# A change to a kernel

A Trainium2 kernel in raw Bass. Each change is traced through the code before it is run; then its result is given, and at the end why.

## The inputs

From the reference program:

~~~python
kernel_name = 'mk_gnn_ffn_d1_gnn_r8_4ca9d3'
~~~

The reference program's inputs, by name, type and shape:

~~~text
x: float32 [6250, 256]
src: int32 [206250]
dst: int32 [206250]
edge_type_16: int32 [206250]
L0_gnn_Wf: float32 [16, 256, 256]
L0_gnn_Wb: float32 [16, 256, 256]
L0_gnn_loop_weight: float32 [256, 256]
L0_gnn_forward_bias: float32 [256]
L0_gnn_backward_bias: float32 [256]
L0_gnn_self_bias: float32 [256]
L0_ffn_attention_mask: float32 [8, 1, 1, 512]
L0_ffn_wr: float32 [256, 1]
L0_ffn_br: float32 [1]
L0_ffn_w1: float32 [256, 1024]
L0_ffn_b1: float32 [1024]
L0_ffn_w2: float32 [1024, 256]
L0_ffn_b2: float32 [256]
~~~

## The kernel

This version passes the check below. Parts that the changes do not touch are left out, as marked.

~~~python
from contextlib import ExitStack
import numpy as np
import concourse.bass as bass
from concourse import mybir
F32 = mybir.dt.float32
BF16 = mybir.dt.bfloat16
I32 = mybir.dt.int32
ALU = mybir.AluOpType
ACT = mybir.ActivationFunctionType
AX = mybir.AxisListType
P = 128
TOP = 0x40000000
# ... lines 13 to 21 left out
def gnn_ffn_kernel(nc, x, src, dst, etype, wf, wb, loop_w, fwd_bias, bwd_bias, self_bias,
                   wr, br, w1, b1, w2, b2, table_f, table_b, x_self, out):
    N, D = x.shape
    E = src.shape[0]
    R = wf.shape[0]
    H = w1.shape[1]
    NB = -(-N // P)
    LAST = N - (NB - 1) * P
    KC = D // P
    HC = H // P
    PAD_ROW = N * R
    EP = 125
    EC = E // EP
    PADS = P - 1
    PASSES = NB
    KEYS = 107 * 16
    K_TOP = max(1, N // 2) - 1
    assert EP * EC == E and EC + PADS <= LANE and N <= 1 << 13 and D == 256
    assert NB % 7 == 0 and NB % 4 == 1
    assert PASSES * TILES * P >= E + NB * PADS and KEYS >= (PASSES + 1) * TILES
    SENTINEL = TOP | (NB << 24) | PAD_ROW
    PB = R * D // 512
    PARTS = 21
    ROW_STAGES = LANE_BITS * (LANE_BITS + 1) // 2 + 1
    ROW_PASSES = 10
    MERGE_PASSES = 4
    SPLIT = ROW_PASSES + 7 * MERGE_PASSES
    RING = 22
    SELF_AT = 6
# ... lines 51 to 56 stand in the diff
            return ctx.enter_context(nc.sbuf_tensor(name, shape, dt))
        def pb(name, shape, dt=F32):
            return ctx.enter_context(nc.psum_tensor(name, shape, dt))
        def sem(name):
            return ctx.enter_context(nc.semaphore(name))
        h_mem = sb("h_mem", [P, NB * D])
        h = h_mem[:, :].rearrange("p (b d) -> p b d", d=D)
        acc_mem = sb("acc_mem", [P, NB * (D + 1)])
        acc = acc_mem[:, :].rearrange("p (b c) -> p b c", c=D + 1)
        skeys = acc_mem[:, 0:2 * LANE].rearrange("p (a f) -> p a f", a=2)
        skeys_i = skeys.bitcast(I32)
        HELD_AT = NB - 3 * LANE // D
        held = h_mem[:, HELD_AT * D:NB * D].rearrange("p (a f) -> p a f", a=3)
        assert RING % 2 == 0 and SPLIT % 2 == 0 and RING + 2 <= HELD_AT <= SPLIT + 2
        work = [acc_mem[:, (2 + a) * LANE:(3 + a) * LANE] for a in range(2)]
        work_i = [w.bitcast(I32) for w in work]
        typ_i = acc_mem[:, 4 * LANE:4 * LANE + EC].bitcast(I32)
        xt2 = acc_mem[:, 0:NB * KC * P].rearrange("p (b c n) -> p b c n", b=NB, c=KC)
        w_mem = sb("w_mem", [P, KC * R * D])
        wrel = w_mem[:, :].rearrange("p (c r o) -> p c r o", c=KC, r=R)
        w1_sb = w_mem[:, 0:KC * H].rearrange("p (c m) -> p c m", c=KC)
        w2_sb = w_mem[:, KC * H:KC * H + HC * D].rearrange("p (c o) -> p c o", c=HC)
        g_mem = sb("g_mem", [P, HALF * (D + 1)])
        grow = g_mem[:, :].rearrange("p (s c) -> p s c", c=D + 1)
        hot_hi = g_mem[:, 0:HIST * 8].bitcast(BF16).rearrange("p (a c v) -> p a c v", a=2, v=8)
        oh_mem = sb("oh_mem", [P, 2 * HALF * P])
        onehot = oh_mem[:, :].rearrange("p (a s n) -> p a s n", a=2, s=HALF)
        hot_lo = oh_mem[:, 0:HIST * 8].bitcast(BF16).rearrange("p (a c v) -> p a c v", a=2, v=8)
        hid = oh_mem[:, 0:HC * 512].rearrange("p (c n) -> p c n", c=HC)
        stage = sb("stage", [P, 2, R * D // 2])
        keys = sb("keys", [P, PASSES * TILES + KEYS], I32)
        ends_i = [keys[:, a * EC:(a + 1) * EC] for a in range(2)]
        loop_sb = sb("loop_sb", [P, KC, D])
        ident = sb("ident", [P, P])
        iota_f = sb("iota_f", [P, P])
        xh = sb("xh", [P, 2, D])
        xts = sb("xts", [P, 2, KC, P])
        bias_bc = sb("bias_bc", [P, 4, D])
        first_at = [4 * LANE + EC]
        def first(size):
            first_at[0] += size
            return acc_mem[:, first_at[0] - size:first_at[0]]
# ... lines 99 to 106 left out
        sgn3 = sb("sgn3", [P, 3, 8])
        small_i = sb("small_i", [P, 16], I32)
        sgn = sb("sgn", [P, 8])
        sgn2 = sb("sgn2", [P, 8])
        padn = sb("padn", [P, 4])
        stats = stage[:, 1, 0:NB * 6].rearrange("p (b c) -> p b c", c=6)
        mv = sb("mv", [P, NB, 2])
        mneg = sb("mneg", [P, NB])
        rstd = sb("rstd", [P, NB])
        lt = sb("lt", [P, NB])
        rows_i = sb("rows_i", [P, 2, HALF + 3], I32)
        loc_i = sb("loc_i", [P, 2, HALF + 3], I32)
        loc_f = sb("loc_f", [P, 2, HALF + 3])
        pad_f = sb("pad_f", [P, 2, HALF + 3])
        blk_i = sb("blk_i", [1, 2, HALF + 3], I32)
        late_at = [0]
        def late(*shape):
            size = int(np.prod(shape))
            at = g_mem[:, late_at[0]:late_at[0] + size]
# ... lines 126 to 132 stand in the diff
        cmp_f = stage[:, 0, 0:WAYS * NB].rearrange("p (w b) -> p w b", w=WAYS)
        cnt_f = late(2, WAYS)
        steps_f = late(WAYS + 1)
        thr = sb("thr", [P, 4])
        tie = late(4, NB)
        wr_sb = sb("wr_sb", [P, KC])
        b1_sb = sb("b1_sb", [P, HC])
# ... lines 140 to 146 stand in the diff
        ring = bank[0:4]
        pj = bank[4:6]
        ps_t = bank[6]
        ps_s = bank[7]
        names = ("x_in edges_in bias_in wf_in wb_in loop_in ffn_in const_ready dve_chain stats_ready "
# ... lines 152 to 158 stand in the diff
        stage_free = [sem("stage_free_lo"), sem("stage_free_hi")]
        gathered = [sem(f"gathered{n}") for n in range(HALF)]
        out_done = [sem("out_done0"), sem("out_done1")]
        block = ctx.enter_context(nc.Block())
        @block.sync
        def _(sp):
            for a in range(2):
                sp.sem_inc(stage_free[a], 1)
            sp.sem_inc(S["ring_in"], 16)
# ... lines 168 to 172 left out
            for c in range(KC):
                sp.dma_start(wrel[:, c], wf[:, c * P:(c + 1) * P, :].rearrange("r p o -> p r o")).then_inc(S["wf_in"], 16)
            sp.dma_start(typ_i[0:EP, :], etype.rearrange("(p c) -> p c", c=EC)).then_inc(S["edges_in"], 16)
            for c in range(KC):
                sp.dma_start(loop_sb[:, c], loop_w[c * P:(c + 1) * P, :]).then_inc(S["loop_in"], 16)
                sp.dma_start(wr_sb[:, c:c + 1], wr[c * P:(c + 1) * P, :]).then_inc(S["bias_in"], 16)
            for n, b in enumerate((fwd_bias, bwd_bias, self_bias, b2)):
                sp.dma_start(bias_bc[:, n, :], b.rearrange("(a d) -> a d", a=1).broadcast_to([P, D])).then_inc(S["bias_in"], 16)
            sp.dma_start(b1_sb[:, :], b1.rearrange("(c p) -> p c", p=P), allow_slow_non_contiguous=True).then_inc(S["bias_in"], 16)
            sp.dma_start(br_sb[:, :], br.rearrange("(a d) -> a d", a=1).broadcast_to([P, 1])).then_inc(S["bias_in"], 16)
            def turn_ring(i, slot, following):
                at = h[:, RING + slot, :]
                sp.wait_ge(S["h_ready"], 2 * i + 3)
                sp.dma_start(x_self[bass.ds(i * P, P), :], at).then_inc(S["ring_out"], 16)
                if following:
                    sp.wait_ge(S["ring_out"], (i - RING + 1) * 16)
                    sp.dma_start(at, x[bass.ds((i + 2) * P, P), :]).then_inc(S["ring_in"], 16)
            def restore(start, stop):
                sp.dma_start(h[:, start:stop, :], x_self[start * P:stop * P, :].rearrange("(b p) d -> p b d", p=P)).then_inc(S["restored"], 16)
            def store_block(table, i, n, between=None):
                t = table.rearrange("(b p r) d -> b p (r d)", p=P, r=R)
                for a in range(2):
                    sp.wait_ge(S["proj_out"], n * PB + (a + 1) * (PB // 2) + 2)
                    sp.dma_start(t[bass.ds(i, 1), :, a * (R * D // 2):(a + 1) * (R * D // 2)].rearrange("a p f -> (a p) f"),
                                 stage[:, a, :]).then_inc(stored[a], 16)
                    sp.wait_ge(stored[a], (n + 1) * 16)
                    sp.sem_inc(stage_free[a], 1)
                    if a == 0 and between is not None:
                        between()
            with sp.Fori(0, NB) as i:
                store_block(table_f, i, i)
            sp.wait_ge(S["proj_done"], NB * PB)
            for c in range(KC):
                sp.dma_start(wrel[:, c], wb[:, c * P:(c + 1) * P, :].rearrange("r p o -> p r o")).then_inc(S["wb_in"], 16)
            with sp.Fori(0, RING) as i:
                store_block(table_b, i, i + NB)
            with sp.Fori(RING // 2, SPLIT // 2) as j:
# ... lines 210 to 217 left out
            sp.wait_ge(S["ring_out"], (SPLIT + 2 - RING) * 16)
            restore(RING, RING + 2)
            restore(SPLIT, SPLIT + 2)
            with sp.Fori(SPLIT + 2, NB) as i:
# ... lines 222 to 225 left out
            with sp.Fori(0, (NB - 1) // 2) as i:
                for a in range(2):
                    sp.wait_ge(S["fin_ready"], 2 * i + a + 2)
                    sp.dma_start(out[bass.ds(i * 2 * P + a * P, P), :], h[:, bass.ds(2 * i + a, 1), :].rearrange("p a d -> p (a d)")).then_inc(out_done[a], 16)
            sp.wait_ge(S["fin_ready"], NB + 1)
# ... lines 231 to 234 left out
        def _(pool):
# ... lines 236 to 249 left out
            g.memset(grow[:, :, D:D + 1], 1.0).then_inc(S["pool_const"], 1)
            def gather(table, i):
                for t in range(TILES):
# ... lines 253 to 256 left out
                    pool.sem_inc(S["gather_go"], 1)
                    g.indirect_dma_start(grow[:, s, 0:D], None, table,
                                         bass.IndirectOffsetOnAxis(rows_i[:, half, s:s + 1], 0)).then_inc(gathered[s], 16)
# ... lines 260 to 262 left out
            with pool.Fori(0, PASSES) as i:
# ... lines 264 to 266 left out
            with pool.Fori(PASSES, 2 * PASSES) as i:
                gather(table_b, i)
            pool.wait_ge(S["mm_done"], 2 * PASSES * TILES + HALF)
            g.memset(ones[:, :], 1.0).then_inc(S["pool_const"], 1)
            pool.wait_ge(S["pool_const"], 12)
            g.affine_select(out=tri[:, :], in_=ones[:, :], compare_op=ALU.is_gt, fill=0.0,
                            base=0, pattern=[[1, P]], channel_multiplier=-1).then_inc(S["pool_const"], 1)
        @block.scalar
        def _(act):
            a_ = nc.scalar
# ... lines 277 to 282 stand in the diff
                a_.activation(xh[:, 0, :], h[:, bass.ds(i if at is None else at, 1), :].rearrange("p a d -> p (a d)"), ACT.Identity,
                              bias=mneg[:, bass.ds(i, 1)]).then_inc(S["xh_part"], 1)
                act.wait_ge(S["xh_part"], n + 1)
                a_.activation(xh[:, 1, :], xh[:, 0, :], ACT.Copy, scale=rstd[:, bass.ds(i, 1)]).then_inc(S["xh_ready"], 1)
            def copy_turned(n, odd):
                act.wait_ge(S["turned"], n + 2)
                a_.activation(xts[:, odd, :, :].rearrange("p c n -> p (c n)"), ps_t[:, odd * KC * P:(odd + 1) * KC * P],
                              ACT.Copy).then_inc(S["xt_ready"], 1)
            def one_hots(i, half):
                act.wait_ge(S["half_ready"], 2 * i + half + 1)
                for s in range(HALF):
                    a_.activation(onehot[:, half, s, :], iota_f[:, :], ACT.Abs, bias=loc_f[:, half, s:s + 1]).then_inc(S["hot_parts"], 1)
                act.wait_ge(S["hot_parts"], (2 * i + half + 1) * HALF)
                both = onehot[:, half, :, :].rearrange("p s n -> p (s n)")
                a_.activation(both, both, ACT.Relu, scale=-1.0, bias=1.0).then_inc(S["onehots_ready"], 1)
            def project_out(n, following, odd, i=None, at=None):
                if following is not None:
                    norm_block(following, n + 1, at)
                for k in range(PB):
                    half, at = k // (PB // 2), k % (PB // 2) * 512
                    if k == TURN_AT and following is not None:
                        copy_turned(n + 1, 1 - odd)
# ... lines 305 to 307 left out
                    a_.activation(stage[:, half, at:at + 512], pj[k % 2][:, :], ACT.Copy).then_inc(S["proj_out"], 1)
                    if i is not None and k == 4:
                        one_hots(i + 1, 0)
                if i is not None:
                    one_hots(i + 1, 1)
            def project_pairs(start, stop, base):
                with act.Fori(start // 2, stop // 2) as j:
                    for a in range(2):
                        project_out(2 * j + a + base, 2 * j + a + 1, (a + base) % 2, 2 * j + a if base else None)
            norm_block(0, 0)
            copy_turned(0, 0)
# ... lines 319 to 323 left out
            def project_ring(i, a):
                act.wait_ge(S["ring_in"], (i + 1 - RING) * 16)
                project_out(i + NB, i + 1, (a + NB) % 2, i, RING + 1 - a)
            with act.Fori(RING // 2, SPLIT // 2) as j:
                for a in range(2):
                    project_ring(2 * j + a, a)
            project_ring(SPLIT, 0)
            act.wait_ge(S["x_in"], 64)
# ... lines 332 to 364 stand in the diff
            act.wait_ge(S["y_done"], NB - 1)
            hidden(NB // 4, P)
        @block.vector
        def _(dve):
            v = nc.vector
            links = [0]
            for name in ("h_ready", "fin_ready"):
                dve.sem_inc(S[name], 1)
            def link(*ins):
                for x_ in ins:
                    links[0] += 1
                    x_.then_inc(S["dve_chain"], 1)
                dve.wait_ge(S["dve_chain"], links[0])
            dve.wait_ge(S["pool_const"], 10)
            link(v.memset(skeys[:, :, :], bits_as_float(SENTINEL)),
                 v.tensor_copy(iota_f[:, :], iota_i[:, :]))
# ... lines 381 to 383 left out
            def step(*ins):
                for x_ in ins:
                    local[0] += 1
                    x_.then_inc(S["loop_chain"], 1)
                dve.wait_ge(S["loop_chain"], local[0])
            def end_steps():
                local[0] = 0
                dve.sem_clear(S["loop_chain"])
            def finish_statistics(mean, var, neg, inv_std, t):
                step(v.tensor_scalar(neg, mean, -1.0, None, ALU.mult),
                     v.tensor_scalar(var, var, 1.0, EPS, ALU.mult, ALU.add))
                step(v.tensor_scalar(t.bitcast(I32), var.bitcast(I32), 1, None, ALU.logical_shift_right))
                step(v.tensor_scalar(inv_std.bitcast(I32), t.bitcast(I32), -1.0, float(0x5F3759DF), ALU.mult, ALU.add))
                for _ in range(3):
                    step(v.tensor_tensor(t, inv_std, inv_std, ALU.mult))
                    step(v.tensor_tensor(t, t, var, ALU.mult))
                    step(v.tensor_scalar(t, t, -0.5, 1.5, ALU.mult, ALU.add))
                    step(v.tensor_tensor(inv_std, inv_std, t, ALU.mult))
# ... lines 402 to 404 left out
            link(v.tensor_copy(inv[:, :], mv[:, :, 1]))
            finish_statistics(mv[:, :, 0], inv[:, :], mneg[:, :], rstd[:, :], lt[:, :])
            end_steps()
            v.tensor_copy(padn[:, 3:4], iota_f[:, 0:1]).then_inc(S["stats_ready"], 1)
            link(*[v.tensor_scalar(small_i[:, 8 + b:9 + b], small_i[:, b:b + 1], b, 1,
                                   ALU.logical_shift_right, ALU.bitwise_and) for b in range(7)])
            link(v.tensor_scalar(sgn[:, 0:7], small_i[:, 8:15], -2.0, 1.0, ALU.mult, ALU.add))
            link(v.tensor_tensor(sgn2[:, 1:7], sgn[:, 0:6], sgn[:, 1:7], ALU.mult))
# ... lines 413 to 416 left out
            link(v.tensor_copy(padn[:, 0:2], small_i[:, 8:10]),
                 v.tensor_copy(iota_f[:, :], hist_s[:, :].bitcast(I32)),
                 v.tensor_copy(sel_lo, hist_c[:, :].bitcast(I32)))
            link(v.tensor_scalar(blkmask, iota_f[:, :], padn[:, 0:1], None, ALU.is_equal),
                 v.tensor_scalar(sel_hi, iota_f[:, 0:64], padn[:, 1:2], None, ALU.is_equal),
                 v.tensor_scalar(sel_lo, sel_lo, padn[:, 1:2], None, ALU.is_equal))
            link(v.tensor_copy(iota_f[:, :], iota_i[:, :]))
            dve.wait_ge(S["edges_in"], 48)
            W = HIST - 6
            for d in range(2):
# ... lines 427 to 429 left out
                for c in range(EC // W):
# ... lines 431 to 433 left out
                    for digit, hot in ((0, hot_hi), (1, hot_lo)):
                        v.tensor_tensor(hot[0:EP, n % 2, 0:W, :],
                                        work_i[digit][0:EP, c * W:(c + 1) * W].unsqueeze(2).broadcast_to([EP, W, 8]),
                                        iota_f[0:EP, 0:8].unsqueeze(1).broadcast_to([EP, W, 8]),
                                        ALU.is_equal).then_inc(S["hot_ready"], 1)
                dve.wait_ge(S["hot_ready"], 2 * (d + 1) * (EC // W))
            for d in range(2):
                dve.wait_ge(S["hist_chunk"], 2 * (EC // W))
                v.tensor_tensor(hist_s[:, :], bank[d][:, 0:P], blkmask, ALU.mult).then_inc(S["hist_masked"], 1)
                dve.wait_ge(S["hist_sum"], d + 1)
                v.tensor_tensor(hist_c[:, :], bank[2][:, 0:64], sel_lo, ALU.mult).then_inc(S["hist_picked"], 1)
                dve.wait_ge(S["hist_total"], d + 1)
                link(v.tensor_scalar(small_i[0:64, 8:9], bank[3][0:64, 0:1], -1.0, None, ALU.mult))
                link(v.tensor_scalar(small_i[0:64, 9:10], small_i[0:64, 8:9], P - 1, None, ALU.bitwise_and))
                link(v.tensor_copy(padn[0:64, 0:1], small_i[0:64, 9:10]))
                link(v.tensor_scalar(small_i[0:64, 10:11], small_i[0:64, 0:1], 24, TOP, ALU.logical_shift_left, ALU.bitwise_or))
                link(v.tensor_tensor(hist_s[0:64, :].bitcast(I32), pad_i[0:64, :],
                                     small_i[0:64, 10:11].broadcast_to([64, P]), ALU.bitwise_or),
                     v.tensor_scalar(work[0][0:64, 0:P], iota_f[0:64, :], padn[0:64, 0:1], None, ALU.is_lt))
# ... lines 453 to 542 left out
            def only_from(c, least, step):
# ... lines 544 to 549 left out
                with dve.Else():
                    if now[2] % 2 != was[2] % 2:
                        v.tensor_copy(now[0], was[0]).then_inc(done, now[1] - was[1])
                    else:
                        dve.sem_inc(done, now[1] - was[1])
            def merge_half(c, part, half, lanes):
# ... lines 556 to 576 left out
                elif part == 2:
                    only_from(c, 5, lambda: (quadrants(1), negate(sgn3[:, 2, bass.ds(c, 1)])))
# ... lines 579 to 584 left out
            with dve.Fori(0, 7) as c:
# ... lines 586 to 589 left out
            def copy_keys(d, q, source):
                dve.wait_ge(S["keys_out"], 4 * d + q + 1)
                to = keys[:, d * PASSES * TILES:d * PASSES * TILES + KEYS].rearrange("p (r c) -> p c r", c=16)
                v.tensor_copy(to[:, 4 * q:4 * q + 4, :],
                              source[:, :].bitcast(I32).rearrange("p (c r) -> p c r", c=4)[:, :, 0:KEYS // 16]).then_inc(S["keys_copied"], 1)
            for q in range(4):
                copy_keys(0, q, bank[q])
            dve.wait_ge(S["keys_copied"], 4)
            def stage_half(i, half, wait):
                kt = keys[:, bass.ds(i * TILES + half * HALF, HALF)]
                v.tensor_scalar(rows_i[:, half, 0:HALF], kt, (1 << ROW_BITS) - 1, None, ALU.bitwise_and).then_inc(S["cmp_ready"], 1)
                v.tensor_scalar(loc_i[:, half, 0:HALF], kt, ROW_BITS, P - 1, ALU.logical_shift_right, ALU.bitwise_and).then_inc(S["cmp_ready"], 1)
                v.tensor_scalar(blk_i[0:1, half, 0:HALF], kt[0:1, :], 24, 63,
                                ALU.logical_shift_right, ALU.bitwise_and).then_inc(S["cmp_ready"], 1)
                dve.wait_ge(S["cmp_ready"], wait + 3)
                v.tensor_scalar(pad_f[:, half, 0:HALF], rows_i[:, half, 0:HALF], float(PAD_ROW), -1000.0,
                                ALU.is_ge, ALU.mult).then_inc(S["cmp_ready"], 1)
                v.tensor_scalar(blk_i[0:1, half, 0:HALF], blk_i[0:1, half, 0:HALF], float(NB - 1), None, ALU.min).then_inc(S["cmp_ready"], 1)
                dve.wait_ge(S["cmp_ready"], wait + 5)
# ... lines 609 to 611 left out
            dve.wait_ge(S["turned"], NB + 2)
            link(v.tensor_copy(held[:, 0, :], skeys[:, 1, :]))
            link(v.memset(acc_mem[:, :], 0.0))
            dve.sem_inc(S["added"], 4)
            def load_blocks(i, half):
                dve.wait_ge(S["half_ready"], 2 * i + half + 1)
                dve.sem_inc(S["blocks_go"], 1)
                _, blocks = nc.values_load_multi_w_load_instructions(
                    blk_i[0:1, half, 0:HALF], engines=(mybir.EngineType.DVE,), min_val=0, max_val=NB - 1,
                    skip_runtime_bounds_check_because="the block is masked to six bits and clamped to the last one")
                return blocks
            def add_tile(i, t, blk):
                dve.wait_ge(S["mm_done"], TILES * i + t + HALF + 1)
                dve.wait_ge(S["added"], TILES * i + t + 4)
                to = acc[:, bass.ds(blk, 1), :].rearrange("p a c -> p (a c)")
                v.tensor_tensor(to, ring[t % 4][:, 0:D + 1], to, ALU.add).then_inc(S["added"], 1)
            def self_loop(i, at):
                hb = h[:, bass.ds(at, 1), :].rearrange("p a d -> p (a d)")
                dve.wait_ge(S["self_done"], i + 1)
                v.scalar_tensor_tensor(out=hb, in0=ps_s[:, 0:D], scalar=2.0, in1=hb, op0=ALU.mult, op1=ALU.add).then_inc(S["h_ready"], 1)
                dve.wait_ge(S["h_ready"], 2 * i + 2)
                v.tensor_tensor(hb, hb, bias_bc[:, 2, :], ALU.add).then_inc(S["h_ready"], 1)
            def add_tiles(i, between=None, at=None):
                for half in range(2):
                    blocks = load_blocks(i, half)
                    for s in range(HALF):
                        t = half * HALF + s
                        add_tile(i, t, blocks[s])
                        if between is not None:
                            between(t)
                        if t == SELF_AT and at is not None:
                            self_loop(i, at)
                    stage_half(i + 1, half, 10 * (i + 1) + 5 * half)
            dve.wait_ge(S["bias_in"], (KC + 6) * 16)
            bufs = [held[:, 1, :], held[:, 2, :]]
            for i in range(ROW_PASSES):
# ... lines 648 to 651 left out
                add_tiles(i, sort_rows, i)
            def merge_passes(start, stop, ringed):
                with dve.Fori(start, stop) as c:
                    for a in range(MERGE_PASSES):
# ... lines 656 to 660 left out
                        add_tiles(i, merge, RING + a % 2 if ringed else i)
# ... lines 662 to 664 left out
            for q in range(4):
                copy_keys(1, q, ps_t)
            dve.wait_ge(S["keys_copied"], 8)
            v.memset(h[:, NB - 1, :], 0.0).then_inc(S["held_free"], 1)
            for a in range(2):
                add_tiles(SPLIT + a, None, RING + a)
            with dve.Fori(SPLIT + 2, PASSES) as i:
                add_tiles(i, None, i)
            def fold_scales(d):
# ... lines 674 to 702 stand in the diff
                finish_statistics(mv[:, 0:CHUNK, 0], lt[:, 0:CHUNK], mneg[:, bass.ds(c * CHUNK, CHUNK)],
                                  rstd[:, bass.ds(c * CHUNK, CHUNK)], lt[:, CHUNK:2 * CHUNK])
                end_steps()
                v.tensor_copy(padn[:, 3:4], iota_f[:, 0:1]).then_inc(S["stats_ready"], 1)
            dve.wait_ge(S["wt_done"], NB)
            link(v.tensor_scalar(wts[:, :], ps_s[:, 0:NB], br_sb[:, 0:1], None, ALU.add))
            link(v.tensor_scalar(wts[:, :], wts[:, :], 0.0, None, ALU.add))
            wt_i = wts[:, :].bitcast(I32)
            link(v.tensor_scalar(key_i[:, 0, :], wt_i, 31, None, ALU.arith_shift_right))
# ... lines 712 to 716 left out
            link(v.tensor_scalar(key_f[:, 0, NB - 1:NB], key_f[:, 0, NB - 1:NB], 1.0, None, ALU.add))
            link(v.tensor_scalar(thr[:, 2:3], small_i[:, 0:1], float(LAST), None, ALU.is_lt))
            link(v.tensor_scalar(key_f[:, 0, NB - 1:NB], key_f[:, 0, NB - 1:NB], thr[:, 2:3], -1.0, ALU.mult, ALU.add))
            link(v.tensor_scalar(steps_f[:, 0:WAYS], iota_f[:, 1:WAYS + 1], 1.0, None, ALU.mult))
            rounds = 0
            for phase in range(2):
                if phase == 1:
                    link(v.tensor_scalar(tie[:, 0, :], key_f[:, 0, :], thr[:, 0:1], None, ALU.is_equal),
                         v.tensor_scalar(tie[:, 1, :], key_f[:, 0, :], thr[:, 0:1], 65537.0, ALU.is_gt, ALU.mult),
                         v.tensor_scalar(tie[:, 2, :], key_f[:, 1, :], 1.0, None, ALU.add))
                    link(v.tensor_tensor(tie[:, 0, :], tie[:, 0, :], tie[:, 2, :], ALU.mult))
                    link(v.tensor_tensor(tie[:, 0, :], tie[:, 0, :], tie[:, 1, :], ALU.add))
                    link(v.tensor_scalar(key_f[:, 0, :], tie[:, 0, :], -1.0, None, ALU.add))
                link(v.memset(thr[:, 0:1], 0.0))
                for step in (4096.0, 256.0, 16.0, 1.0):
                    link(v.tensor_scalar(cnt_f[:, 0, :], steps_f[:, 0:WAYS], step, thr[:, 0:1], ALU.mult, ALU.add))
                    link(v.tensor_tensor(cmp_f, key_f[:, 0, :].unsqueeze(1).broadcast_to([P, WAYS, NB]),
                                         cnt_f[:, 0, :].unsqueeze(2).broadcast_to([P, WAYS, NB]), ALU.is_ge))
                    v.tensor_reduce(cnt_f[:, 1, :], cmp_f, AX.X, ALU.add).then_inc(S["wt_ready"], 1)
                    rounds += 1
                    dve.wait_ge(S["cnt_done"], rounds)
                    link(v.tensor_scalar(cnt_f[:, 1, :], ps_t[:, 0:WAYS], float(K_TOP), step, ALU.is_ge, ALU.mult))
                    link(v.tensor_reduce(thr[:, 1:2], cnt_f[:, 1, :], AX.X, ALU.add))
                    link(v.tensor_tensor(thr[:, 0:1], thr[:, 0:1], thr[:, 1:2], ALU.add))
            link(v.tensor_scalar(tie[:, 0, :], key_f[:, 0, :], thr[:, 0:1], None, ALU.is_gt))
            v.tensor_scalar(tie[:, 1, :], key_f[:, 0, :], thr[:, 0:1], None, ALU.is_equal).then_inc(S["wt_ready"], 1)
            rounds += 1
            dve.wait_ge(S["cnt_done"], rounds)
            link(v.tensor_reduce(thr[:, 1:2], ps_t[:, 0:NB], AX.X, ALU.add),
                 v.tensor_copy(tie[:, 2, :], ps_t[:, NB:2 * NB]),
                 v.memset(key_f[:, 1, :], 0.0))
            link(v.tensor_scalar(thr[:, 1:2], thr[:, 1:2], -1.0, float(K_TOP), ALU.mult, ALU.add),
                 v.tensor_tensor_scan(tie[:, 3, :], tie[:, 2, :], key_f[:, 1, :], 0.0, ALU.add, ALU.add))
            link(v.tensor_tensor(tie[:, 3, :], tie[:, 3, :], tie[:, 2, :], ALU.subtract))
            link(v.tensor_tensor(tie[:, 3, :], tie[:, 3, :], ps_t[:, 2 * NB:3 * NB], ALU.add))
            link(v.tensor_scalar(tie[:, 3, :], tie[:, 3, :], thr[:, 1:2], None, ALU.is_lt))
# ... lines 753 to 778 stand in the diff
            pe.sem_inc(S["mm_done"], HALF)
            pe.sem_inc(S["turned"], 1)
            def count_chunk(n):
                d, c, W = n // 5, n % 5, HIST // 16
                pe.wait_ge(S["hot_ready"], 2 * n + 2)
                for k in range(W):
                    last = te.matmul(bank[d][:, 0:P], hot_hi[0:EP, n % 2, 16 * k:16 * k + 16, :].rearrange("p c v -> p (c v)"),
                                     hot_lo[0:EP, n % 2, 16 * k:16 * k + 16, :].rearrange("p c v -> p (c v)"),
                                     start=c == 0 and k == 0, stop=c == 4 and k == W - 1)
                last.then_inc(S["hist_chunk"], 1)
            def pick_counts(n):
                d = n // 2
                if n % 2 == 0:
                    pe.wait_ge(S["hist_masked"], d + 1)
                    te.matmul(bank[2][:, 0:64], hist_s[:, :], sel_hi, start=True, stop=True).then_inc(S["hist_sum"], 1)
                else:
                    pe.wait_ge(S["hist_picked"], d + 1)
                    te.matmul(bank[3][0:64, 0:1], hist_c[:, :], one, start=True, stop=True).then_inc(S["hist_total"], 1)
            def turn_block(n, odd):
                pe.wait_ge(S["xh_ready"], n + 1)
                for c in range(KC):
                    at = (odd * KC + c) * P
                    last = te.transpose(ps_t[:, at:at + P], xh[:, 1, c * P:(c + 1) * P], ident[:, :])
                last.then_inc(S["turned"], 1)
            def project_bank(n, k, odd):
                pe.wait_ge(S["proj_out"], PB * n + k + 1)
                for c in range(KC):
                    last = te.matmul(pj[k % 2][:, :], xts[:, odd, c, :], wrel[:, c, 2 * k:2 * k + 2, :].rearrange("p r o -> p (r o)"),
                                     start=c == 0, stop=c == KC - 1)
                last.then_inc(S["proj_done"], 1)
            def project(n, odd, between=None):
                pe.wait_ge(S["xt_ready"], n + 2)
                for k in range(PB):
                    if k == TURN_AT:
                        turn_block(n + 1, 1 - odd)
                    project_bank(n, k, odd)
                    if between is not None:
                        between(k)
            pe.wait_ge(S["pool_const"], 10)
            turn_block(0, 0)
            pe.wait_ge(S["wf_in"], KC * 16)
# ... lines 820 to 826 left out
            with pe.Fori(3, (NB - 1) // 2) as j:
# ... lines 828 to 830 left out
            def turn_keys(d, lanes, q, to):
                for c in range(4):
                    at = (4 * q + c) * P
                    last = te.transpose(to[:, c * P:(c + 1) * P], lanes[:, at:at + P], ident[:, :])
                last.then_inc(S["keys_out"], 1)
            pe.wait_ge(S["sorted_ready"], 1)
            for q in range(4):
                turn_keys(0, skeys[:, 0, :], q, bank[q])
            def sum_tile(i, t):
# ... lines 840 to 844 left out
                te.matmul(ring[t % 4][:, 0:D + 1], onehot[:, half, s, :], grow[:, s, :], start=True, stop=True).then_inc(S["mm_done"], 1)
            pe.wait_ge(S["wb_in"], KC * 16)
            pe.wait_ge(S["loop_in"], KC * 16)
            def forward_pass(i, odd, turn_next):
                n = i + NB
                pe.wait_ge(S["xt_ready"], n + 2)
                pe.wait_ge(S["h_ready"], 2 * i + 1)
                for c in range(KC):
                    last = te.matmul(ps_s[:, 0:D], xts[:, odd, c, :], loop_sb[:, c, :], start=c == 0, stop=c == KC - 1)
                last.then_inc(S["self_done"], 1)
                for t in range(2):
                    sum_tile(i, t)
                for k in range(PB):
                    if k == TURN_AT and turn_next:
                        turn_block(n + 1, 1 - odd)
                    project_bank(n, k, odd)
                    for t in range(2 + 4 * k, 2 + 4 * k + 4):
                        sum_tile(i, t)
            with pe.Fori(0, SPLIT // 2) as j:
# ... lines 864 to 866 left out
            pe.wait_ge(S["xt_ready"], SPLIT + NB + 2)
            for q in range(4):
                if q:
                    pe.wait_ge(S["keys_copied"], 4 + q)
                turn_keys(1, held[:, 0, :], q, ps_t)
            pe.wait_ge(S["keys_copied"], 8)
            with pe.Fori(SPLIT // 2, (NB - 1) // 2) as j:
                for a in range(2):
                    forward_pass(2 * j + a, (a + NB) % 2, True)
            forward_pass(NB - 1, (2 * NB - 1) % 2, False)
# ... lines 877 to 891 stand in the diff
                pe.wait_ge(S["wt_ready"], n + 1)
                if n < 8:
                    te.matmul(ps_t[:, 0:WAYS], ones[:, :], cnt_f[:, 1, :], start=True, stop=True).then_inc(S["cnt_done"], 1)
# ... lines 895 to 901 stand in the diff
                    for c in range(KC):
# ... lines 903 to 935 stand in the diff
       "b1": "L0_ffn_b1", "w2": "L0_ffn_w2", "b2": "L0_ffn_b2"}
def kernel(**inputs):
    import concourse.bacc as bacc
    from concourse.bass_utils import run_bass_kernel_spmd
    nc = bacc.Bacc("TRN2", target_bir_lowering=False, num_devices=1)
    arrays, args = {}, {}
    for name, given in INS.items():
        a = np.ascontiguousarray(inputs[given])
# ... lines 944 to 947 left out
    rows = -(-n // P) * P * rels
    for name in ("table_f", "table_b"):
        args[name] = nc.dram_tensor(name, (rows, d), F32).ap()
# ... lines 951 to 955 left out
~~~

## The check

Each version is built for the chip and then run in the instruction-level simulator with its race detector on. The run must end, and the outputs must be finite and agree with the reference within bounds. A version can fail by a data race, a semaphore race, a deadlock, NaN or inf, wrong values, a read of memory that it has not written, or a refusal by the build. The simulator fills memory that was never written with NaN and refuses most reads of bytes that still belong to an earlier tile. The race detector takes semaphore waits and drains, with what follows from them, as order. Queue order serves between TensorE's matmuls and transposes, except in the row-tile case below; on another engine it does not order a compute instruction's write after an earlier compute instruction's read, whatever the distance. It also counts as data races, when nothing orders them, two engines on one PSUM bank and 32-partition quadrant, reads included; two matmuls from different row tiles of one tiling mode into one bank and quadrant; and two Pool instructions in which different Q7 cores both read or both write the same 16 partitions, the cores being counted from each operand's start partition. A wait on an engine's compute instruction covers its earlier compute instructions. Most reads of SBUF or PSUM bytes last written under another tensor's name are refused, padding included.

## Change 1, to the kernel above

~~~diff
--- before.py
+++ after.py
@@ -51,6 +51,8 @@
     TURN_AT = PB - 2
     CHUNK = 7
     EARLY = 4
+    NORMS = 2 * CHUNK
+    assert (EARLY - 1) * NORMS + CHUNK == NB
     WAYS = 15
     with ExitStack() as ctx:
         def sb(name, shape, dt=F32):
@@ -126,7 +128,7 @@
             late_at[0] += size
             return at if len(shape) == 1 else at.rearrange("p (a b) -> p a b", a=shape[0])
         inv = sb("inv", [P, NB])
-        has = sb("has", [P, NB])
+        has = sb("has", [P, 2, NB])
         wts = late(NB)
         key_i = late(2, NB).bitcast(I32)
         key_f = late(2, NB)
@@ -140,7 +142,7 @@
         br_sb = sb("br_sb", [P, 1])
         wsel = late(NB)
         y_kept = w_mem[:, KC * H + HC * D:KC * H + HC * D + EARLY * 4 * D].rearrange("p (b d) -> p b d", d=D)
-        ybuf = late(2, D)
+        ybuf = late(8, D)
         tri = late(P)
         ones = late(P)
         bank = [pb(f"bank{n}", [P, 512]) for n in range(8)]
@@ -152,7 +154,7 @@
                  "hot_ready hist_chunk hist_masked hist_sum hist_picked hist_total "
                  "keys_out keys_copied sorted_ready held_free stage_done xh_part xh_ready turned xt_ready "
                  "proj_done proj_out half_ready hot_parts onehots_ready mm_done added self_done h_ready "
-                 "ring_out ring_in restored wt_done wt_ready cmp_ready cnt_done y_out loop_chain fin_steps hid_done hid_ready "
+                 "ring_out ring_in restored wt_done wt_ready cmp_ready cnt_done y_out loop_chain fin_steps folded zeroed hid_done hid_ready "
                  "y_done fin_ready gather_go blocks_go pool_const xt2_ready wt_mask").split()
         S = {n: sem(n) for n in names}
         stored = [sem("stored_lo"), sem("stored_hi")]
@@ -277,6 +279,7 @@
             act.sem_inc(S["proj_out"], 2)
             act.sem_inc(S["xt_ready"], 1)
             act.sem_inc(S["xt2_ready"], 1)
+            act.sem_inc(S["y_out"], 4)
             act.wait_ge(S["stats_ready"], 1)
             def norm_block(i, n, at=None):
                 act.wait_ge(S["turned"], n + 1)
@@ -332,33 +335,53 @@
             project_out(SPLIT + 1 + NB, SPLIT + 2, (1 + NB) % 2, SPLIT + 1)
             project_pairs(SPLIT + 2, NB - 1, NB)
             project_out(2 * NB - 1, None, (2 * NB - 1) % 2, NB - 1)
+            with act.Fori(0, NB // CHUNK) as c:
+                act.wait_ge(S["folded"], c + 1)
+                a_.activation(acc[:, bass.ds(c * CHUNK, CHUNK), :].rearrange("p b c -> p (b c)"),
+                              iota_f[:, 0:1].broadcast_to([P, CHUNK * (D + 1)]), ACT.Copy).then_inc(S["zeroed"], 1)
             with act.Fori(PASSES, 2 * PASSES - 1) as i:
                 for half in range(2):
                     one_hots(i + 1, half)
-            def norm_chunk(c):
-                act.wait_ge(S["stats_ready"], c + 2)
-                with act.Fori(CHUNK * c, CHUNK * (c + 1)) as i:
-                    norm_block(i, i + 2 * NB)
-                    act.wait_ge(S["turned"], i + 2 * NB + 2)
-                    a_.activation(xts[:, 0, :, :].rearrange("p c n -> p (c n)"), ps_t[:, 0:KC * P], ACT.Copy).then_inc(S["xt_ready"], 1)
-                    a_.activation(xt2[:, bass.ds(i, 1)].rearrange("p a c n -> p (a c n)"), ps_t[:, 0:KC * P],
-                                  ACT.Copy).then_inc(S["xt2_ready"], 1)
-            def hidden(g, width):
+            def copy_late(i, odd):
+                copy_turned(i + 2 * NB, odd)
+                a_.activation(xt2[:, bass.ds(i, 1)].rearrange("p a c n -> p (a c n)"), ps_t[:, odd * KC * P:(odd + 1) * KC * P],
+                              ACT.Copy).then_inc(S["xt2_ready"], 1)
+            def hidden(g, width, between=None):
                 for m in range(HC):
                     act.wait_ge(S["hid_done"], g * HC + m + 1)
                     a_.activation(hid[:, m, 0:width], bank[m % 2][:, 0:width], ACT.Gelu_apprx_tanh,
                                   bias=b1_sb[:, m:m + 1]).then_inc(S["hid_ready"], 1)
-            def keep(g):
+                    if between is not None:
+                        between(m)
+            def keep(g, between=None):
                 for q in range(4):
+                    if between is not None:
+                        between(2 * q)
                     act.wait_ge(S["y_done"], 4 * g + q + 1)
-                    a_.activation(y_kept[:, 4 * g + q, :], bank[2 + q][:, 0:D], ACT.Copy).then_inc(S["y_out"], 1)
-            norm_chunk(0)
+                    a_.activation(y_kept[:, bass.ds(4 * g + q, 1), :].rearrange("p a d -> p (a d)"), bank[2 + q][:, 0:D],
+                                  ACT.Copy).then_inc(S["y_out"], 1)
+                    if between is not None:
+                        between(2 * q + 1)
+            act.wait_ge(S["stats_ready"], 2)
+            norm_block(0, 2 * NB)
+            for i in range(CHUNK):
+                if i + 1 < CHUNK:
+                    norm_block(i + 1, i + 1 + 2 * NB)
+                copy_late(i, i % 2)
             act.wait_ge(S["ffn_in"], 32)
-            for g in range(EARLY):
-                hidden(g, 4 * P)
-                keep(g)
-                for c in range(2 * g + 1, min(2 * g + 3, NB // CHUNK)):
-                    norm_chunk(c)
+            with act.Fori(0, EARLY - 1) as g:
+                def norm_next(n):
+                    i = CHUNK + NORMS * g + n
+                    if 0 < n <= NORMS:
+                        copy_late(i - 1, (CHUNK + n - 1) % 2)
+                    if n < NORMS:
+                        if n % CHUNK == 0:
+                            act.wait_ge(S["stats_ready"], 2 * g + n // CHUNK + 3)
+                        norm_block(i, i + 2 * NB)
+                hidden(g, 4 * P, norm_next)
+                keep(g, lambda k: norm_next(HC + k))
+            hidden(EARLY - 1, 4 * P)
+            keep(EARLY - 1)
             with act.Fori(EARLY, NB // 4) as g:
                 act.wait_ge(S["y_done"], 4 * g)
                 hidden(g, 4 * P)
@@ -674,29 +697,36 @@
                 dve.wait_ge(S["added"], (d + 1) * PASSES * TILES + 4)
                 dve.wait_ge(S["h_ready"], 2 * NB + 1)
                 link(v.tensor_scalar(inv[:, :], acc[:, :, D], 1.0, None, ALU.max),
-                     v.tensor_scalar(has[:, :], acc[:, :, D], 1.0, None, ALU.min))
+                     v.tensor_scalar(has[:, d, :], acc[:, :, D], 1.0, None, ALU.min))
                 link(v.reciprocal(inv[:, :], inv[:, :]))
-                link(v.tensor_tensor(inv[:, :], inv[:, :], has[:, :], ALU.mult))
-            def fold_chunk(d, c):
+                link(v.tensor_tensor(inv[:, :], inv[:, :], has[:, d, :], ALU.mult))
+            def fold_sums(c):
                 rows = [h[:, bass.ds(c * CHUNK + b, 1), :].rearrange("p a d -> p (a d)") for b in range(CHUNK)]
                 step(*[v.scalar_tensor_tensor(
                     out=rows[b], in0=acc[:, bass.ds(c * CHUNK + b, 1), 0:D].rearrange("p a d -> p (a d)"),
                     scalar=inv[:, bass.ds(c * CHUNK + b, 1)], in1=rows[b], op0=ALU.mult, op1=ALU.add) for b in range(CHUNK)])
-                step(*[v.scalar_tensor_tensor(
-                    out=rows[b], in0=bias_bc[:, d, :], scalar=has[:, bass.ds(c * CHUNK + b, 1)],
-                    in1=rows[b], op0=ALU.mult, op1=ALU.add) for b in range(CHUNK)])
                 return rows
+            def fold_bias(d, i):
+                hb = h[:, bass.ds(i, 1), :].rearrange("p a d -> p (a d)")
+                return v.scalar_tensor_tensor(out=hb, in0=bias_bc[:, d, :], scalar=has[:, d, bass.ds(i, 1)], in1=hb,
+                                              op0=ALU.mult, op1=ALU.add)
             dve.wait_ge(S["restored"], 3 * 16)
             fold_scales(0)
             with dve.Fori(0, NB // CHUNK) as c:
-                fold_chunk(0, c)
+                fold_sums(c)
                 end_steps()
-            link(v.memset(acc_mem[:, :], 0.0))
+                v.tensor_copy(padn[:, 3:4], iota_f[:, 0:1]).then_inc(S["folded"], 1)
+            dve.wait_ge(S["zeroed"], NB // CHUNK)
             with dve.Fori(PASSES, 2 * PASSES) as i:
-                add_tiles(i)
+                def bias_on_the_way(t):
+                    if t == SELF_AT:
+                        fold_bias(0, i - PASSES).then_inc(S["h_ready"], 1)
+                add_tiles(i, bias_on_the_way)
+            dve.wait_ge(S["h_ready"], 3 * NB + 1)
             fold_scales(1)
             with dve.Fori(0, NB // CHUNK) as c:
-                rows = fold_chunk(1, c)
+                rows = fold_sums(c)
+                step(*[fold_bias(1, c * CHUNK + b) for b in range(CHUNK)])
                 step(*[v.bn_stats(stats[:, b, :], rows[b]) for b in range(CHUNK)])
                 step(*[v.bn_aggr(mv[:, b, :], stats[:, b, :]) for b in range(CHUNK)])
                 step(v.tensor_copy(lt[:, 0:CHUNK], mv[:, 0:CHUNK, 1]))
@@ -753,26 +783,29 @@
             link(v.tensor_tensor(tie[:, 3, :], tie[:, 3, :], tie[:, 1, :], ALU.mult))
             link(v.tensor_tensor(tie[:, 3, :], tie[:, 3, :], tie[:, 0, :], ALU.add))
             link(v.tensor_tensor(wsel[:, :], tie[:, 3, :], wts[:, :], ALU.mult))
-            def finish_block(i, second):
-                hb = h[:, bass.ds(i, 1), :].rearrange("p a d -> p (a d)")
-                v.tensor_scalar(ybuf[:, 0, :], hb, mneg[:, bass.ds(i, 1)], rstd[:, bass.ds(i, 1)],
-                                ALU.add, ALU.mult).then_inc(S["fin_steps"], 1)
-                v.tensor_tensor(ybuf[:, 1, :], second, bias_bc[:, 3, :], ALU.add).then_inc(S["fin_steps"], 1)
-                dve.wait_ge(S["fin_steps"], 3 * i + 1)
-                v.tensor_tensor(hb, hb, ybuf[:, 0, :], ALU.add).then_inc(S["fin_steps"], 1)
-                dve.wait_ge(S["fin_steps"], 3 * i + 3)
-                v.scalar_tensor_tensor(out=hb, in0=ybuf[:, 1, :], scalar=wsel[:, bass.ds(i, 1)], in1=hb,
-                                       op0=ALU.mult, op1=ALU.add).then_inc(S["fin_ready"], 1)
-                dve.wait_ge(S["fin_ready"], i + 2)
-            dve.wait_ge(S["y_out"], 4 * EARLY)
-            with dve.Fori(0, 4 * EARLY) as i:
-                finish_block(i, y_kept[:, bass.ds(i, 1), :].rearrange("p a d -> p (a d)"))
+            def finish_blocks(g, seconds):
+                n = len(seconds)
+                rows = [h[:, bass.ds(4 * g + q, 1), :].rearrange("p a d -> p (a d)") for q in range(n)]
+                for q in range(n):
+                    v.tensor_scalar(ybuf[:, q, :], rows[q], mneg[:, bass.ds(4 * g + q, 1)], rstd[:, bass.ds(4 * g + q, 1)],
+                                    ALU.add, ALU.mult).then_inc(S["fin_steps"], 1)
+                dve.wait_ge(S["fin_steps"], 12 * g + n)
+                for q in range(n):
+                    v.tensor_tensor(rows[q], rows[q], ybuf[:, q, :], ALU.add).then_inc(S["fin_steps"], 1)
+                for q in range(n):
+                    dve.wait_ge(S["y_done"], 4 * g + q + 1)
+                    v.tensor_tensor(ybuf[:, 4 + q, :], seconds[q], bias_bc[:, 3, :], ALU.add).then_inc(S["fin_steps"], 1)
+                dve.wait_ge(S["fin_steps"], 12 * g + 3 * n)
+                for q in range(n):
+                    v.scalar_tensor_tensor(out=rows[q], in0=ybuf[:, 4 + q, :], scalar=wsel[:, bass.ds(4 * g + q, 1)],
+                                           in1=rows[q], op0=ALU.mult, op1=ALU.add).then_inc(S["fin_ready"], 1)
+                dve.wait_ge(S["fin_ready"], 4 * g + n + 1)
+            dve.wait_ge(S["y_out"], 4 * EARLY + 4)
+            with dve.Fori(0, EARLY) as g:
+                finish_blocks(g, [y_kept[:, bass.ds(4 * g + q, 1), :].rearrange("p a d -> p (a d)") for q in range(4)])
             with dve.Fori(EARLY, NB // 4) as g:
-                for q in range(4):
-                    dve.wait_ge(S["y_done"], 4 * g + q + 1)
-                    finish_block(4 * g + q, bank[2 + q][:, 0:D])
-            dve.wait_ge(S["y_done"], NB)
-            finish_block(NB - 1, bank[2][:, 0:D])
+                finish_blocks(g, [bank[2 + q][:, 0:D] for q in range(4)])
+            finish_blocks(NB // 4, [bank[2][:, 0:D]])
         @block.tensor
         def _(pe):
             te = nc.tensor
@@ -877,15 +910,15 @@
             with pe.Fori(PASSES, 2 * PASSES) as i:
                 for t in range(TILES):
                     sum_tile(i, t)
-            def norm_chunk(c):
-                with pe.Fori(CHUNK * c, CHUNK * (c + 1)) as i:
-                    pe.wait_ge(S["xt2_ready"], i + 1)
-                    turn_block(i + 2 * NB, 0)
-                    pe.wait_ge(S["xt2_ready"], i + 2)
-                    for k in range(KC):
-                        last = te.matmul(ps_s[:, bass.ds(i, 1)], xts[:, 0, k, :], wr_sb[:, k:k + 1],
-                                         start=k == 0, stop=k == KC - 1)
-                    last.then_inc(S["wt_done"], 1)
+            def router(i, odd):
+                pe.wait_ge(S["xt2_ready"], i + 2)
+                for k in range(KC):
+                    last = te.matmul(ps_s[:, bass.ds(i, 1)], xts[:, odd, k, :], wr_sb[:, k:k + 1],
+                                     start=k == 0, stop=k == KC - 1)
+                last.then_inc(S["wt_done"], 1)
+            def turn_late(i, odd):
+                pe.wait_ge(S["xt2_ready"], i + 1)
+                turn_block(i + 2 * NB, odd)
             def count_round(n):
                 if n == 0:
                     pe.wait_ge(S["pool_const"], 13)
@@ -895,7 +928,7 @@
                 else:
                     te.matmul(ps_t[:, 0:2 * NB], ones[:, :], tie[:, 0:2, :].rearrange("p a b -> p (a b)"), start=True, stop=True)
                     te.matmul(ps_t[:, 2 * NB:3 * NB], tri[:, :], tie[:, 1, :], start=True, stop=True).then_inc(S["cnt_done"], 1)
-            def ffn_group(g, blocks, rounds=0):
+            def ffn_group(g, blocks, between=None, early=True):
                 for m in range(HC):
                     if m >= 2:
                         pe.wait_ge(S["hid_ready"], g * HC + m - 1)
@@ -903,33 +936,45 @@
                         last = te.matmul(bank[m % 2][:, 0:blocks * P], w1_sb[:, c, m * P:(m + 1) * P],
                                          xt2[:, bass.ds(g * 4, blocks), c, :], start=c == 0, stop=c == KC - 1)
                     last.then_inc(S["hid_done"], 1)
-                    if rounds and m % 2:
-                        count_round(m // 2)
+                    if between is not None:
+                        between(m)
                 for q in range(blocks):
+                    if early:
+                        pe.wait_ge(S["y_out"], 4 * g + q + 1)
+                    else:
+                        pe.wait_ge(S["fin_ready"], 4 * (g - 1) + q + 2)
                     for m in range(HC):
                         if q == 0:
                             pe.wait_ge(S["hid_ready"], g * HC + m + 1)
                         last = te.matmul(bank[2 + q][:, 0:D], hid[:, m, q * P:(q + 1) * P], w2_sb[:, m, :],
                                          start=m == 0, stop=m == HC - 1)
+                        if between is not None and m == HC // 2 - 1:
+                            between(HC + 2 * q)
                     last.then_inc(S["y_done"], 1)
-                    if rounds:
-                        count_round(4 + q)
-            norm_chunk(0)
+                    if between is not None:
+                        between(HC + 2 * q + 1)
+            for i in range(CHUNK + 1):
+                if i < CHUNK:
+                    if i >= 2:
+                        pe.wait_ge(S["xt2_ready"], i)
+                    turn_block(i + 2 * NB, i % 2)
+                if i > 0:
+                    router(i - 1, (i - 1) % 2)
             pe.wait_ge(S["ffn_in"], 32)
-            for g in range(EARLY):
-                if g:
-                    pe.wait_ge(S["y_out"], 4 * g)
-                ffn_group(g, 4, rounds=9 if g == EARLY - 1 else 0)
-                for c in range(2 * g + 1, min(2 * g + 3, NB // CHUNK)):
-                    norm_chunk(c)
-            pe.wait_ge(S["y_out"], 4 * EARLY)
+            with pe.Fori(0, EARLY - 1) as g:
+                def norm_next(n):
+                    i = CHUNK + NORMS * g + n
+                    if 1 < n <= NORMS + 1:
+                        router(i - 2, (CHUNK + n) % 2)
+                    if 0 < n <= NORMS:
+                        turn_late(i - 1, (CHUNK + n - 1) % 2)
+                ffn_group(g, 4, norm_next)
+            ffn_group(EARLY - 1, 4, lambda n: count_round(n // 2) if n % 2 else None)
             count_round(8)
             ffn_group(EARLY, 4)
             with pe.Fori(EARLY + 1, NB // 4) as g:
-                pe.wait_ge(S["fin_ready"], 4 * g + 1)
-                ffn_group(g, 4)
-            pe.wait_ge(S["fin_ready"], NB)
-            ffn_group(NB // 4, 1)
+                ffn_group(g, 4, early=False)
+            ffn_group(NB // 4, 1, early=False)
 INS = {"x": "x", "src": "src", "dst": "dst", "etype": "edge_type_16", "wf": "L0_gnn_Wf", "wb": "L0_gnn_Wb",
        "loop_w": "L0_gnn_loop_weight", "fwd_bias": "L0_gnn_forward_bias", "bwd_bias": "L0_gnn_backward_bias",
        "self_bias": "L0_gnn_self_bias", "wr": "L0_ffn_wr", "br": "L0_ffn_br", "w1": "L0_ffn_w1",
~~~

### Trace

1. Inventory in diff order.
- `NORMS`, assert: `(4-1)*14 + 7 == NB`.
- `has` gains a direction axis; `ybuf` grows from `late(2, D)` to `late(8, D)` in `g_mem`.
- New semaphores `folded`, `zeroed`; `y_out` starts at 4.
- ScalarE: zeroing of `acc`, `copy_late` with both halves of `ps_t` and `xts`, `norm_next` interleaved in `hidden` and `keep`.
- VectorE: `fold_sums`, `fold_bias` moved into the backward passes on `h_ready`, `finish_blocks` by fours.
- TensorE: `router`, `turn_late`, `ffn_group` with `between` and `early`, a prologue over `CHUNK + 1` trips.

2. Constants. The assert gives NB = 49. In the printed code `project_out` uses `k == 4`, and `KEYS` = 1712 must be at least 50*TILES. With 2+4*PB tiles, PB = 8 gives TILES = 34, HALF = 17, 50*34 = 1700. So R = 16, and `count_round` over m//2 and 4+q with nine rounds gives HC = 8.

3. `late` space: `g_mem` holds 17*257 = 4369 words. The printed allocations are 49+98+98+30+16+196+49+2048+128+128 = 2840 words. Lines between them are partly unprinted, but 1500 words remain; `has` adds 196 bytes. No sign of a space refusal.

4. Zeroing `acc` on ScalarE. VectorE runs `fold_sums(c)`, whose `step` waits on completion, then a `tensor_copy` increments `folded`; ScalarE waits `folded >= c + 1` and writes seven blocks, reading `iota_f[:, 0:1]`, which is 0. Could the ones column be lost before it is read? `fold_scales(0)` has already read column D under `link`. VectorE then does `dve.wait_ge(S["zeroed"], NB // CHUNK)` = 7 before `add_tiles`. Ordered.

5. `fold_bias` under way. `h_ready` stands at 1+98 = 99; 49 increments give 148 = `3 * NB + 1`, which is waited for before `fold_scales(1)`. `has[:, 0, :]` is not overwritten by direction 1. Each row of `h` was written by waited-for `fold_sums`. Closed by that wait.

6. `y_out`: start 4. Group g, bank `2+q` needs 4g+q+1. For g=0, q=0: 1, met. For g=1, q=0: 5, met by the first kept block. For g=4 (EARLY), q=3: 20 = 4+16, met after all keeps. `early=False`, g=5, q=0: `fin_ready >= 18`; start 1 plus blocks 0..16 is 18, so block 16, the last reader of bank 2, is done. Last group g=12, q=0: 46 = 1+45, blocks 0..44. Consistent.

7. `finish_blocks`: g=0, n=4: `fin_steps` 4, then 12 after 4 adds and 4 bias additions; g=1 waits 16. g=12, n=1: 145, then 147; 12*12 = 144 plus 3. Good. VectorE reading bank `2+q` while TensorE writes bank `3+q` is a different bank. `ybuf` reuse is covered by the `fin_ready` wait.

8. The loop form of `norm_next`. ScalarE trip g=0: n=0 norms block 7 (waits `stats_ready` 3); n=1 copies block 7, norms 8; n=14 copies 20. TensorE: n=1 `turn_late(7)`, n=2 `router(7)`, `turn_late(8)`; n=15 `router(20)`. `turn_late(b)` waits `xt2_ready >= b + 1`, and with start 1 that means blocks 0..b-1 are fully copied. Each turn follows the previous copy out of `ps_t`. Last trip g=2: n=15 is router of block 35+13 = 48. Counts close, and no cycle arises, since copy 7 needs turn 7, and norm 8 follows copy 7.

9. Now the prologue, where the waits differ. TensorE:
`if i >= 2: pe.wait_ge(S["xt2_ready"], i)` then `turn_block(i + 2 * NB, i % 2)`, then `router(i - 1, ...)`.
ScalarE: `norm_block(0, 2 * NB)`, then for each i `norm_block(i + 1, i + 1 + 2 * NB)` followed by `copy_late(i, i % 2)`.
Here the norm of the next block precedes the copy of the current one. Question: can TensorE write `ps_t` while ScalarE reads it?

10. By hand, n = 98 for block 0. `norm_block(0)` brings `xh_ready` to 99; TensorE `turn_block(98, 0)` writes `ps_t[:, 0:256]` and brings `turned` to 100 (start 1). ScalarE `norm_block(1, 99)` waits `turned >= 100`, then brings `xh_ready` to 100. Next ScalarE issues `copy_turned(98, 0)`, waiting `turned >= 100`, already met, and reads `ps_t[:, 0:256]`; `copy_late` then reads the same columns again into `xt2`. Meanwhile TensorE at i=1 has no `xt2_ready` wait; `turn_block(99, 1)` waits only `xh_ready >= 100`, raised before that copy. It writes `ps_t[:, 256:512]`.
Nothing orders this transpose with the two copies.

11. Are the halves separate banks? `ps_t = bank[6]`, and `bank = [pb(f"bank{n}", [P, 512]) ...]` is 512 fp32 words, 2 KiB, exactly one bank on all partitions. The Trainium skill (PSUM) states that TensorE writing and ScalarE reading one bank and quadrant collide even at disjoint columns. The columns differ here, the bank and all four quadrants do not.

12. Next trip: i=2 waits `xt2_ready >= 2`, meaning block 0 copied. `turn_block(100, 0)` needs `xh_ready >= 101`, raised by `norm_block(2)`, issued before `copy_late(1)`. The copy of block 1, columns 256:512, again overlaps the turn of block 2. Trips through i=6 repeat the pattern. The loop's stricter `turn_late` wait (step 8) is absent here. In the older pipeline `copy_turned(n + 1, ...)` precedes the next `norm_block`, so a turn waited transitively for the copy; here the order is reversed.

13. Does something else order them? `router(0)` waits `xt2_ready >= 2` but comes after `turn_block(99, 1)` on TensorE. On ScalarE, `copy_late(0)` waits only for `turned >= 100`, not 101. So neither direction is closed.

14. Remaining places. `xts[odd]`: copy of block i follows turn i, which follows `router(i-2)` on TensorE, so no overwrite under a read. `xh[:, 1]` is guarded by `turned >= n + 1`. `xt2` ends chunk c at 7(c+1)*256 words, below the start of `acc` chunk c+1, with `stats_ready` guarding. `hid` is rewritten only after `hid_done` of the next group, behind the last reader on TensorE.

15. Weighing. Counters add up and no deadlock was found; values would be right if accesses did not collide. The prologue's transposes of blocks 1 to 6 are unordered with the ScalarE copies from the same PSUM bank on every schedule, which the race check counts. Forecast: a data race on `bank6`, first between `turn_block(2 * NB + 1, 1)` and the copies of block 0.

Verdict before the run: it fails with a data race (chance of passing: 5 in 100).

### Result

The version failed with a data race.

~~~text
PsumBankConflict: PSUM bank conflict (core 0): PE WRITE(bank6) and the earlier Activation READ(bank6) both use PSUM bank 6, partitions 0-31, and nothing orders them: the earlier instruction is Activation instruction #4619 and engine PE is only synchronized with Activation instructions through #4617.
Prior Instruction I-2080 : ACT Activation out=[dt.float32@acc_mem_set:[[12593, 128], [1, 256]]] in=[dt.float32@bank6_set:[[512, 128], [1, 256]], 0, 1, 0] func=ActivationFunctionType.Copy  update:S[xt2_ready]++1
Current Instruction I-16805 :  PE Matmult wait:S[xh_ready]>=100 out=[dt.float32@bank6_set+256:[[512, 128], [1, 128]]] in=[dt.float32@ident_set:[[128, 128], [1, 128]], dt.float32@xh_set+256:[[512, 128], [1, 128]]] start_tensor_calc=True stop_tensor_calc=True is_transpose=True tile_size=(128, 128) tile_position=(0, 0) 
~~~

## Trying a fix

Step 10 found it: `xh_ready` >= 100 releases block 1's transpose into `bank6_set+256`, while Activation #4619, block 0's `xt2_ready` copy, reads `bank6`; PE is synchronized only through #4617. The prologue's wait must be `xt2_ready` >= `i + 1`, as in `turn_late`.

~~~diff
--- before.py
+++ after.py
@@ -956,6 +956,5 @@
             for i in range(CHUNK + 1):
                 if i < CHUNK:
-                    if i >= 2:
-                        pe.wait_ge(S["xt2_ready"], i)
+                    pe.wait_ge(S["xt2_ready"], i + 1)
                     turn_block(i + 2 * NB, i % 2)
                 if i > 0:
~~~

`xt2_ready` starts at 1, so `i + 1` means that both copies of blocks 0 to `i - 1` are complete before block `i` is transposed. ScalarE's copy of block `i - 1` waits only for that block's own turn, so no cycle arises and block 0 starts at once. The loop already holds this order. No space or count changes. The remaining risk is a second fault hidden in the interleaved groups or in `finish_blocks`. Chance of passing: 87 in 100.

The patched version passed the check.

The pass confirms that `i + 1` closes the reported conflict and that the interleaved groups and `finish_blocks` hold in the simulator; the patched version was not run on a chip. It is a cure. It gives up only the overlap of a prologue transpose with the previous block's copies, which one bank never allowed; norm before copy stays. `turn_late` already has the full wait, so the loop needs no mending.

## Why change 1 failed

The rule is in the check, and in the Trainium skill's PSUM page: two engines must be kept apart per bank and 32-partition quadrant, disjoint columns included. Before the change, `norm_chunk` on TensorE waited for `xt2_ready` at `i + 1` ahead of every `turn_block`, so both copies of the block before were complete. On a chip, accesses that overlap in time do harm: that page measured error 1004 and wrong reads.

The trace in hindsight. Steps 9 to 13 decided it: they set the missing wait at `i = 1` and the short one from `i = 2` against the norm-before-copy order, with the counts 99 and 100 correct. The message names the transpose of block 1 and the second of the two copies of block 0.

Step 3 is false in "Lines between them are partly unprinted": the listing and diff together print every `late` call from `wts` to `ones`, totalling 2840 of 4369 words, so 1529 remain.

Step 4's value 0 for `iota_f[:, 0:1]` and step 2's TILES and HALF rest on left-out lines. The patched version's pass, changing only the prologue's wait, supports the closings of steps 4 to 8 and 14 in the simulator. No second fault showed.

When a pipeline is changed so that the next block's producer is issued before the current block's copy out of PSUM, check that the matmul or transpose is ordered after that copy, for example by a wait on it or on a compute instruction or drain that follows it on its engine, counting the semaphore's initial value, even if the two use different columns of one bank and quadrant.
